# A change to a kernel

A Trainium2 kernel in raw Bass. Each change is traced through the code before it is run; then its result is given, and at the end why.

## The inputs

From the reference program:

~~~python
kernel_name = 'mk_macaron_d1_jaxref_r8_7b21a2'
_drawn_inputs = setup_inputs
def setup_inputs(seed: int=0):
    np.random.seed(seed)
    _w = jnp.asarray
    def _L0_attn_setup():
        import jax, jax.numpy as jnp
        import numpy as np
        HIDDEN = 256
        N_HEADS = 16
        N_KV_HEADS = 4
        HEAD_DIM = 128
        THETA = 10000.0
        MASK_NEG = -2.3819763e+38
        def apply_rotary_emb(x, theta=THETA):
            B, S, H, D = x.shape
            half = D // 2
            freqs = 1.0 / theta ** (jnp.arange(0, D, 2, dtype=jnp.float32) / D)
            ang = jnp.arange(S, dtype=jnp.float32)[:, None] * freqs[None, :]
            cos = jnp.cos(ang)[None, :, None, :]
            sin = jnp.sin(ang)[None, :, None, :]
            xf = x.astype(jnp.float32)
            x1, x2 = (xf[..., :half], xf[..., half:])
            real = x1 * cos - x2 * sin
            imag = x1 * sin + x2 * cos
            return jnp.concatenate([real, imag], axis=-1).astype(x.dtype)
        key = jax.random.key(seed)
        k1, k2, k3 = jax.random.split(key, 3)
        B, S = (2, 256)
        lim_qkv = 1.0 / np.sqrt(HIDDEN)
        lim_o = 1.0 / np.sqrt(N_HEADS * HEAD_DIM)
        x = jax.random.normal(k1, (B, S, HIDDEN), dtype=jnp.float32)
        Wqkv = jax.random.uniform(k2, (HIDDEN, (N_HEADS + 2 * N_KV_HEADS) * HEAD_DIM), minval=-lim_qkv, maxval=lim_qkv, dtype=jnp.float32)
        Wo = jax.random.uniform(k3, (N_HEADS * HEAD_DIM, HIDDEN), minval=-lim_o, maxval=lim_o, dtype=jnp.float32)
        return {'x': x, 'Wqkv': Wqkv, 'Wo': Wo}
    _L0_attn_in = _L0_attn_setup()
    def _L0_ffn_setup():
        import jax, jax.numpy as jnp
        import numpy as np
        B, T, D, F, E, K = (2, 128, 256, 96, 16, 2)
        key = jax.random.key(seed)
        k0, k1, k2, k3, k4 = jax.random.split(key, 5)
        scale = 0.02
        return {'x': jax.random.normal(k0, (B, T, D), dtype=jnp.float32), 'router_w': jax.random.normal(k1, (D, E), dtype=jnp.float32) * scale, 'gate_w': jax.random.normal(k2, (E, D, F), dtype=jnp.float32) * scale, 'up_w': jax.random.normal(k3, (E, D, F), dtype=jnp.float32) * scale, 'down_w': jax.random.normal(k4, (E, F, D), dtype=jnp.float32) * scale}
    _L0_ffn_in = _L0_ffn_setup()
    _d = {'L0_attn_x': _L0_attn_in['x'], 'L0_attn_Wqkv': _L0_attn_in['Wqkv'], 'L0_attn_Wo': _L0_attn_in['Wo'], 'L0_ffn_router_w': _L0_ffn_in['router_w'], 'L0_ffn_gate_w': _L0_ffn_in['gate_w'], 'L0_ffn_up_w': _L0_ffn_in['up_w'], 'L0_ffn_down_w': _L0_ffn_in['down_w']}
    _x0 = _d['L0_attn_x']
    _d['L0_attn_x'] = jax.random.normal(jax.random.fold_in(jax.random.key(seed), 1), (4, 512, 256), dtype=_x0.dtype)
    del _x0
    return _d
def setup_inputs(seed=0):
    import zlib
    import numpy as np
    out = dict(_drawn_inputs(seed))
    spreads = {}
    factors = {'L0_ffn_router_w': 8.0,
     'L0_ffn_gate_w': 7.789,
     'L0_ffn_up_w': 7.719,
     'L0_ffn_down_w': 7.69}
    for name, (base, spread) in spreads.items():
        noise = np.random.default_rng([zlib.crc32(name.encode()), seed]).standard_normal(out[name].shape)
        drawn = base * np.exp(spread * noise) if base else spread * noise
        out[name] = jnp.asarray(drawn.astype(out[name].dtype))
    for name, factor in factors.items():
        out[name] = (out[name] * factor).astype(out[name].dtype)
    return out
~~~

## The kernel

This version passes the check below. Parts that the changes do not touch are left out, as marked.

~~~python
from contextlib import ExitStack
import concourse.bass as bass
import numpy as np
from concourse import mybir
F32 = mybir.dt.float32
F32R = mybir.dt.float32r
BF16 = mybir.dt.bfloat16
I32 = mybir.dt.int32
ALU = mybir.AluOpType
ACT = mybir.ActivationFunctionType
AX_X = mybir.AxisListType.X
P = 128
EPS = 1e-5
class Sizes:
    def __init__(self, x, wqkv, wo, router, gate):
        self.B, self.S, self.D = x
        self.E, _, self.F = gate
        self.EF = self.E * self.F
        self.NC = self.EF // P
        self.T = self.S // P
        self.K = self.D // P
        self.H = wo[0] // P
        self.KV = (wqkv[1] // P - self.H) // 2
        self.G = self.H // self.KV
# ... lines 25 to 29 left out
        self.UA = self.UQ + self.UO
def build(nc, A, z, attn=True, ffn2=True):
    with ExitStack() as ctx:
        program(nc, A, z, ctx, attn, ffn2)
def program(nc, A, z, ctx, attn, ffn2):
    B, S, D, E, T, K, NC, G, KV = z.B, z.S, z.D, z.E, z.T, z.K, z.NC, z.G, z.KV
    def sb(name, shape, dt, at=ctx):
        return at.enter_context(nc.sbuf_tensor("sb_" + name, shape, dt))
    def sem(name):
        return ctx.enter_context(nc.semaphore(name))
# ... lines 40 to 56 left out
    rinv = sb("rinv", [P, 2, G], F32)
    with ExitStack() as own:
        stage = sb("stage", [P, 4, 512], F32, own)
        hh = sb("hh", [P, 2, 512], F32R, own)
        hl = sb("hl", [P, 2, 512], F32R, own)
# ... lines 62 to 73 left out
    ps = ctx.enter_context(nc.psum_tensor("ps", [P, 8, 512], F32))
    GATE, UP, CB, DOWN, MISC, LOG = 0, 1, 2, 3, 5, 7
# ... lines 76 to 83 left out
    cb_done = sem("cb_done")
    down_done = sem("down_done")
    silu_done = sem("silu_done")
    su_done = sem("su_done")
    h_done = sem("h_done")
    hi_done = sem("hi_done")
    lo_done = sem("lo_done")
    stat_step = sem("stat_step")
    xn_done = sem("xn_done")
# ... lines 93 to 101 left out
    combT_done = sem("combT_done")
    ffn_evac = sem("ffn_evac")
    ffn_back = sem("ffn_back")
    x_done = sem("x_done")
    out_done = sem("out_done")
    comb_zero = sem("comb_zero")
    sems = """aw_lo aw_hi tab_in ax_hi ax_lo axn_done axT_done axf_done proj_done proj_act proj_dve rope_mul rope_sum
        q_hi q_lo s_done nmax_done exp_done norm_done recip_done pt_done pt_hi pt_lo pv_done a_hi a_lo wo_done xadd_done v_hi v_lo refill""".split()
    sm = {n: sem(n) for n in sems}
    aw_in = [sem(f"aw_in{i}") for i in range(2)]
    (aw_lo, aw_hi, tab_in, ax_hi, ax_lo, axn_done, axT_done, axf_done, proj_done, proj_act, proj_dve, rope_mul, rope_sum,
     q_hi, q_lo, s_done, nmax_done, exp_done, norm_done, recip_done, pt_done, pt_hi, pt_lo, pv_done, a_hi, a_lo, wo_done,
     xadd_done, v_hi, v_lo, refill) = (sm[n] for n in sems)
    UB = KV * T
    PB = KV * T * (T + 1) // 2
    SBANK, TBANK, OBANK, WBANK, JBANK = 0, 3, 5, 6, 7
    def tiles_before(k):
        g, i = divmod(k, T)
        return g * T * (T + 1) // 2 + i * (i + 1) // 2
    def bank_of(m):
        return SBANK + (1 if m == UB * G - 1 else m % 3)
    def bank_before(m):
        M = UB * G
        return next(d for d in range(1, 9) if bank_of((m - d) % M) == bank_of(m % M))
    KCOL, VCOL = G, G + 1
    TASKS = {0: [("mid", KCOL)], 1: [("mid", 0)], 2: [("mid", 1), ("end", 2)], 3: [("mid", 3), ("end", VCOL)]}
    LN_AT = 11
    order = [(k, place, col) for k in range(UB) for place in ("mid", "end") for pl, col in
             ([(p_, c_) for p_, c_ in TASKS[k % T] if p_ == place] + ([("end", -1 - kk) for kk in range(K)] if k == LN_AT and place == "end" else []))]
    JN = len(order)
    def task_count(k, place, col):
        more, k = divmod(k, UB)
        n = order.index((k, place, col))
        before = order[:n]
        dv = sum(c >= 0 for _, _, c in before)
        vs = sum(c == VCOL for _, _, c in before)
        full_dv, full_vs = sum(c >= 0 for _, _, c in order), KV
        first = (K + G + 2, G + 2, 1)
        return (first[0] + more * JN + n, first[1] + more * full_dv + dv,
                first[1] - 1 + more * (full_dv - full_vs) + dv - vs, first[2] + more * full_vs + vs)
    JB = JN, (G + 2) * KV, (G + 1) * KV, KV
    def set_base(g):
        return 24 if g % 2 == 0 else 0
    def q_at(g, h, part):
        return wF[:, set_base(g) + 2 * h + part]
    def k_at(g, part):
        return wF[:, set_base(g) + 2 * G + part]
    def v_at(g, part):
        return wF[:, set_base(g) + 2 * G + 2 + part]
    def pT_at(n, part):
        return wF[:, 12 + 2 * (n % 4) + part]
    def a_at(k, part):
        return wF[:, 20 + 2 * (k % 2) + part]
    def qkv_w(g, col, k, part):
        at = (col % 2) * D + k * P
        return wA[:, 2 * (3 * g + col // 2) + part, at:at + P]
    def wo_w(g, h, part):
        hq = G * g + h
        at = (hq % 2) * D
        return wA[:, 2 * (z.UQ + hq // 2) + part, at:at + D]
    SCALE = float(P) ** -0.5
    HP = P // 2
    AU = z.UA // B
    FIRST = [KCOL, *range(G), VCOL]
    LAST_GROUP = UB - T
    def tasks_at(k, which):
        return [(place, col) for kk, place, col in order
                if kk == k % UB and which and (which is True or (kk < LAST_GROUP and col >= 0))]
    def run_steps(eng, step):
        step(0, 0, True, False, True)
        step(0, 1, True, True, True)
        with eng.Fori(0, B - 1) as b:
            for k in range(2, UB + 2):
                step(b, k, True, True, True)
        for k in range(2, UB):
            step(B - 1, k, True, True, "own")
        step(B - 1, UB, False, True, False)
        step(B - 1, UB + 1, False, False, False)
    def ffn_w(turn, u, part):
        return wF[:, 2 * u + part] if turn == 0 or u >= z.UG else wA[:, 2 * u + part]
    def gu_w(wt, c, which, k, part):
        at = (2 * which + k) * P
        return wt[:, 2 * c + part, at:at + P]
    def down_w(wt, base, c, k, part):
        at = (c % 2) * D + k * P
        return wt[:, 2 * (base + c // 2) + part, at:at + P]
    chain = {"n": 0, "loop": 0}
    block = ctx.enter_context(nc.Block())
    N1 = B
    @block.sync
    def _(sp):
        for b in range(B):
            if b == 1:
                sp.dma_start(ident[:], A["ident"]).then_inc(const_in, 16)
                sp.dma_start(router[:], A["router"]).then_inc(const_in, 16)
                sp.dma_start(revidx[:], A["revidx"]).then_inc(const_in, 16)
                sp.dma_start(identb[:], A["identb"]).then_inc(const_in, 16)
                sp.dma_start(expand[:], A["expand"]).then_inc(const_in, 16)
                sp.dma_start(causal[:], A["causal"]).then_inc(const_in, 16)
            sp.dma_start(x[:, b], A["x"][b]).then_inc(x_in, 16)
            if b == 0:
                for u in range(4):
                    sp.dma_start(stage[:, u], A["wffn"][u]).then_inc(raw_in[u], 16)
        for u in range(4, z.UF):
            sp.wait_ge(w_lo_p if u % 2 else w_lo_d, (u - 4) // 2 + 1)
            sp.dma_start(stage[:, u % 4], A["wffn"][u]).then_inc(raw_in[u % 4], 16)
        if attn:
            sp.wait_ge(w_lo_d, z.UF // 2)
            sp.wait_ge(w_lo_p, z.UF // 2)
            with sp.Fori(0, B) as b:
                for j in range(AU):
                    sp.wait_ge(aw_lo, b * AU + max(j - 1, 0))
                    sp.dma_start(stage[:, j % 2], A["wattn"][bass.ds(b * AU + j, 1)].rearrange("a p c -> p (a c)"))\
                      .then_inc(aw_in[j % 2], 16)
            sp.wait_ge(down_done, B * NC)
            sp.wait_ge(lo_done, B * NC)
            sp.dma_start(cos[:], A["cos"]).then_inc(tab_in, 16)
            sp.dma_start(sin[:], A["sin"]).then_inc(tab_in, 16)
        if ffn2:
            sp.wait_ge(xadd_done, B * UB)
            sp.dma_start(expand[:], A["expand"]).then_inc(refill, 16)
            for u in range(z.UF):
                if u >= 4:
                    sp.wait_ge(w_lo_p if u % 2 else w_lo_d, z.UF // 2 + (u - 4) // 2 + 1)
                sp.dma_start(stage[:, u % 4], A["wffn"][u]).then_inc(raw_in[u % 4], 16)
            for b in range(B):
                sp.wait_ge(x_done, N1 + b + 1)
                sp.dma_start(A["out"][b], x[:, b]).then_inc(out_done, 16)
        else:
            for b in range(B):
                sp.wait_ge(xadd_done, B * UB) if attn else sp.wait_ge(x_done, b + 1)
                sp.dma_start(A["out"][b], x[:, b]).then_inc(out_done, 16)
        sp.wait_ge(out_done, 16 * B)
    @block.scalar
    def _(act):
        def weights_hi(turn, u):
            act.wait_ge(raw_in[u % 4], 16 * (u // 4 + 1 + turn * len(range(u % 4, z.UF, 4))))
            nc.scalar.activation(ffn_w(turn, u, 0), stage[:, u % 4], ACT.Copy).then_inc(w_hi, 1)
        def attn_w_hi(b, j):
            act.wait_ge(aw_in[j % 2], 16 * (len(range(j % 2, AU, 2)) * b + j // 2 + 1))
            dst = wA[:, 2 * (AU * b + j)] if type(b) is int else \
                wA[:, bass.ds((b * AU + j) * 2, 1)].rearrange("p a c -> p (a c)")
            nc.scalar.activation(dst, stage[:, j % 2], ACT.Copy).then_inc(aw_hi, 1)
        def xf_copy(n):
            act.wait_ge(xnT_done, n + 1)
            nc.scalar.activation(xf[:], ps[:, MISC:MISC + 2], ACT.Copy).then_inc(xf_done, 1)
        def x_hi(n):
            for k in range(K):
                nc.scalar.activation(xh[:, k], xf[:, k], ACT.Copy).then_inc(xh_done, 1)
        def logit_exp(n):
            act.wait_ge(lshift_done, n + 1)
            nc.scalar.activation(lg[:, 1], lg[:, 0], ACT.Exp).then_inc(lexp_done, 1)
        def combT_copy(n):
            act.wait_ge(combT_ps, n + 1)
            nc.scalar.activation(combT[:], ps[:, LOG].bitcast(BF16)[:, 0:S], ACT.Copy).then_inc(combT_done, 1)
        def silu(n, c):
            cc = n * NC + c
            act.wait_ge(gate_done, cc + 1)
            if not (type(n) is int and cc < 2):
                act.wait_ge(lo_done, cc - 1)
            nc.scalar.activation(stage[:, 2 + c % 2], ps[:, GATE], ACT.Silu).then_inc(silu_done, 1)
        def h_hi(n, c):
            cc = n * NC + c
            act.wait_ge(h_done, cc + 1)
            if not (type(n) is int and cc < 2):
                act.wait_ge(down_done, cc - 1)
            nc.scalar.activation(hh[:, c % 2], stage[:, 2 + c % 2], ACT.Copy).then_inc(hi_done, 1)
        def first(n):
            xf_copy(n)
            act.wait_ge(xf_done, n + 1)
            x_hi(n)
            logit_exp(n)
            combT_copy(n)
        def batch(turn, n, last):
            for c in range(1, NC + 1):
                if c < NC or not last:
                    if c == NC:
                        act.wait_ge(up_done, (n + 1) * NC)
                        act.wait_ge(xf_done, n + 2)
                        x_hi(n + 1)
                        act.wait_ge(cb_done, (n + 1) * NC)
                        combT_copy(n + 1)
                    silu(n, c) if c < NC else silu(n + 1, 0)
                    h_hi(n, c) if c < NC else h_hi(n + 1, 0)
                if turn == 0 and attn and c % 2 and c // 2 < AU:
                    attn_w_hi(n, c // 2)
                if c == 4 and not last:
                    act.wait_ge(logit_done, n + 1)
                    act.wait_ge(xl_done, n + 1)
                    xf_copy(n + 1)
                if c == 7 and not last:
                    logit_exp(n + 1)
            act.wait_ge(down_done, (n + 1) * NC)
            nc.scalar.activation(work[:], ps[:, DOWN:DOWN + 2], ACT.Copy, scale=0.5).then_inc(ffn_evac, 1)
        def ffn(n0):
            first(n0)
            silu(n0, 0)
            h_hi(n0, 0)
            with act.Fori(n0, n0 + B - 1) as n:
                batch(n0 // B, n, False)
            batch(n0 // B, n0 + B - 1, True)
        def ax_copy(b, kk, n):
            act.wait_ge(proj_done, n + 1)
            if not (type(b) is int and b < 0):
                act.wait_ge(ax_lo, K * (b + 1))
            nc.scalar.activation(xf[:, kk], ps[:, JBANK], ACT.Copy).then_inc(proj_act, 1)
        def ax_his(b):
            for kk in range(K):
                nc.scalar.activation(xh[:, kk], xf[:, kk], ACT.Copy).then_inc(ax_hi, 1)
        def task(b, k, place, col, counts=None):
            c = counts or [JB[i] * b + v for i, v in enumerate(task_count(k, place, col))]
            if col < 0:
                return ax_copy(b, -1 - col, c[0])
            g = k // T + 1
            act.wait_ge(proj_done, c[0] + 1)
            if col == VCOL:
                if k >= 0:
                    act.wait_ge(pv_done, b * PB + tiles_before(g * T - T))
                nc.scalar.activation(v_at(g, 0), ps[:, JBANK], ACT.Copy).then_inc(proj_act, 1)
                return
            act.wait_ge(q_lo, c[2])
            act.wait_ge(proj_dve, c[1] + 1)
            scale = 1.0 if col == KCOL else SCALE
            nc.scalar.activation(ropeB[0:HP], ps[HP:P, JBANK], ACT.Copy, scale=scale)
            nc.scalar.activation(ropeB[HP:P], ps[0:HP, JBANK], ACT.Copy, scale=scale).then_inc(proj_act, 1)
        def rope_hi(b, k, place, col, counts=None):
            c = counts or [JB[i] * b + v for i, v in enumerate(task_count(k, place, col))]
            g = k // T + 1
            act.wait_ge(rope_sum, c[2] + 1)
            if k >= 0:
                act.wait_ge(s_done, b * UB * G + (g - 1) * T * G)
            dst = k_at(g, 0) if col == KCOL else q_at(g, col, 0)
            nc.scalar.activation(dst, ropeA[:], ACT.Copy).then_inc(q_hi, 1)
        def exp(b, k, h):
            i = k % T
            m = b * UB * G + k * G + h
            act.wait_ge(nmax_done, m + 1)
            if not (type(b) is int and b == 0 and k < 2):
                act.wait_ge(pt_done, b * PB + tiles_before(k - 1))
            nc.scalar.activation(prob[k % 2][:, h, 0:(i + 1) * P], ps[:, bank_of((k * G + h) % (UB * G)), 0:(i + 1) * P],
                                 ACT.Exp, bias=nmax[:, k % 2, h:h + 1], accum_out=ssum[:, k % 2, h:h + 1]).then_inc(exp_done, 1)
        def pt_his(b, k, j):
            n = b * PB + tiles_before(k) + j
            act.wait_ge(pt_done, n + 1)
            if not (type(b) is int and b == 0 and tiles_before(k) + j < 4):
                act.wait_ge(pv_done, b * PB + max(tiles_before(k) + j - 3, 0))
            nc.scalar.activation(pT_at(tiles_before(k) + j, 0), ps[:, TBANK + (tiles_before(k) + j) % 2], ACT.Copy).then_inc(pt_hi, 1)
        def a_his(b, k):
            act.wait_ge(pv_done, b * PB + tiles_before(k + 1))
            if not (type(b) is int and b == 0 and k < 2):
                act.wait_ge(wo_done, b * UB + k - 1)
            nc.scalar.activation(a_at(k, 0), ps[:, OBANK], ACT.Copy).then_inc(a_hi, 1)
        def step(b, k, scores, values, tasks):
            i, ip = k % T, (k - 1) % T
            jobs = tasks_at(k, tasks)
            if k % UB == LAST_GROUP and tasks is True:
                act.wait_ge(proj_done, JN * (b + k // UB) + task_count(LAST_GROUP - 1, "end", VCOL)[0] + 1)
                act.wait_ge(proj_act, JN * (b + k // UB) + task_count(LN_AT, "end", -K)[0] + 1)
                ax_his(b)
            for h in range(G):
                if scores:
                    exp(b, k, h)
                if h >= 1 and values and h - 1 <= ip:
                    pt_his(b, k - 1, h - 1)
                if h == 1:
                    for place, col in jobs:
                        if place == "mid":
                            task(b, k, place, col)
            if values and ip >= G - 1:
                pt_his(b, k - 1, G - 1)
            for place, col in jobs:
                if place == "mid":
                    rope_hi(b, k, place, col)
            if values:
                a_his(b, k - 1)
            for place, col in jobs:
                if place == "end":
                    task(b, k, place, col)
            for place, col in jobs:
                if place == "end" and 0 <= col < VCOL:
                    rope_hi(b, k, place, col)
        def attention():
            act.wait_ge(down_done, B * NC)
            act.wait_ge(lo_done, B * NC)
            for kk in range(K):
                ax_copy(-1, kk, kk)
            act.wait_ge(proj_act, K)
            ax_his(0)
            for n, col in enumerate(FIRST):
                task(0, -1, "", col, counts=[K + n, n, n, 0])
                if col != VCOL:
                    rope_hi(0, -1, "", col, counts=[K + n, n, n, 0])
            run_steps(act, step)
        for u in range(z.UF):
            weights_hi(0, u)
# ... lines 397 to 406 left out
    def _(dve):
        def link(ins):
            ins.then_inc(stat_step, 1)
            chain["n"] += 1
            dve.wait_ge(stat_step, chain["n"] + chain["loop"])
        def norm(n, b):
            for t in range(T):
                norm_stats(b, t)
            rsqrt_start()
            for _ in range(3):
                rsqrt_step()
            for t in range(T):
                ins = nc.vector.tensor_scalar(work[:, t * D:(t + 1) * D], xb(b, t), mv[:, 0, t:t + 1], rs[:, 1, t:t + 1],
                                              ALU.subtract, ALU.mult)
            ins.then_inc(xn_done, 1)
        def xb(b, t):
            return x[:, b, t] if type(b) is int else x[:, bass.ds(b, 1), t].rearrange("p a d -> p (a d)")
        def x_lo(n):
            for k in range(K):
                dve.wait_ge(xh_done, K * n + k + 1)
                nc.vector.tensor_tensor(xl[:, k], xf[:, k], xh[:, k].bitcast(F32), ALU.subtract).then_inc(xl_done, 1)
        def bc(a):
            return a.rearrange("p (t o) -> p t o", o=1).broadcast_to([P, T, E])
        rev = revidx[:].rearrange("p (o e) -> p o e", o=1).broadcast_to([P, T, E])
        def route_shift(n):
            dve.wait_ge(logit_done, n + 1)
            L = ps[:, LOG, 0:T * E].rearrange("p (t e) -> p t e", t=T)
            link(nc.vector.tensor_reduce(lm[:, 0], L, AX_X, ALU.max))
            nc.vector.tensor_tensor(lg[:, 0], L, bc(lm[:, 0]), ALU.subtract).then_inc(lshift_done, 1)
        def pick(e, m, eq, oh):
            link(nc.vector.tensor_reduce(m, e, AX_X, ALU.max))
            link(nc.vector.tensor_tensor(eq, e, bc(m), ALU.is_ge))
            link(nc.vector.tensor_tensor(eq, eq, rev, ALU.mult))
            link(nc.vector.tensor_reduce(lm[:, 2], eq, AX_X, ALU.max))
            link(nc.vector.tensor_tensor(oh, eq, bc(lm[:, 2]), ALU.is_ge))
        def route_first(n):
            dve.wait_ge(lexp_done, n + 1)
            pick(lg[:, 1], lm[:, 0], lg[:, 2], lg[:, 3])
            link(nc.vector.scalar_tensor_tensor(lg[:, 0], lg[:, 3], -4.0, lg[:, 1], ALU.mult, ALU.add))
        def route_second(n):
            pick(lg[:, 0], lm[:, 1], lg[:, 2], lg[:, 4])
        def route_parts(n):
            link(nc.vector.tensor_tensor(lg[:, 3], lg[:, 3], lg[:, 4], ALU.add))
            link(nc.vector.tensor_tensor(lg[:, 3], lg[:, 3], lg[:, 1], ALU.mult))
            link(nc.vector.tensor_tensor(lm[:, 3], lm[:, 0], lm[:, 1], ALU.add))
            link(nc.vector.reciprocal(lm[:, 3], lm[:, 3]))
            link(nc.vector.tensor_tensor(lg[:, 0], lg[:, 3], bc(lm[:, 3]), ALU.mult))
            link(nc.vector.tensor_copy(comb[:, :, 0:E], lg[:, 0]))
            link(nc.vector.tensor_tensor(lg[:, 2], lg[:, 0], comb[:, :, 0:E], ALU.subtract))
            link(nc.vector.tensor_copy(comb[:, :, E:2 * E], lg[:, 2]))
            link(nc.vector.tensor_tensor(lg[:, 4], lg[:, 2], comb[:, :, E:2 * E], ALU.subtract))
            nc.vector.tensor_copy(comb[:, :, 2 * E:3 * E], lg[:, 4]).then_inc(comb_done, 1)
        def norm_stats(b, t):
            nc.vector.bn_stats(stats[:, t], xb(b, t)).then_inc(stat_step, 1)
            chain["n"] += 1
# ... lines 462 to 478 left out
        def rsqrt_step():
            v, y, a, b2 = rs[:, 0], rs[:, 1], rs[:, 2], rs[:, 3]
            link(nc.vector.tensor_tensor(a, y, y, ALU.mult))
            link(nc.vector.scalar_tensor_tensor(b2, a, -0.5, v, ALU.mult, ALU.mult))
            link(nc.vector.scalar_tensor_tensor(y, b2, 1.5, y, ALU.add, ALU.mult))
        def normalise(b):
            for t in range(T):
                ins = nc.vector.tensor_scalar(work[:, t * D:(t + 1) * D], xb(b, t), mv[:, 0, t:t + 1], rs[:, 1, t:t + 1],
                                              ALU.subtract, ALU.mult)
            ins.then_inc(axn_done, 1)
        def ax_los(b):
            for kk in range(K):
                dve.wait_ge(ax_hi, K * b + kk + 1)
                nc.vector.tensor_tensor(xl[:, kk], xf[:, kk], xh[:, kk].bitcast(F32), ALU.subtract).then_inc(ax_lo, 1)
        def task(b, k, place, col, counts=None):
            if col < 0:
                return
            c = counts or [JB[i] * b + v for i, v in enumerate(task_count(k, place, col))]
            g = k // T + 1
            if col == VCOL:
                dve.wait_ge(proj_act, c[0] + 1)
                nc.vector.tensor_tensor(v_at(g, 1), ps[:, JBANK], v_at(g, 0).bitcast(F32), ALU.subtract).then_inc(proj_dve, 1)
                return
            dve.wait_ge(proj_done, c[0] + 1)
            dve.wait_ge(q_lo, c[2])
            nc.vector.scalar_tensor_tensor(ropeA[:], ps[:, JBANK], 1.0 if col == KCOL else SCALE, cos[:],
                                           ALU.mult, ALU.mult).then_inc(proj_dve, 1)
        def maximum(b, k, h):
            i = k % T
            m = b * UB * G + k * G + h
            dve.wait_ge(s_done, m + 1)
            if not (type(b) is int and b == 0 and k < 2):
                dve.wait_ge(exp_done, m - 2 * G + 1)
            nc.vector.tensor_reduce(nmax[:, k % 2, h:h + 1], ps[:, bank_of((k * G + h) % (UB * G)), 0:(i + 1) * P],
                                    AX_X, ALU.max, negate=True).then_inc(nmax_done, 1)
        def pt_los(b, k, j):
            n = b * PB + tiles_before(k) + j
            dve.wait_ge(pt_hi, n + 1)
            nc.vector.tensor_tensor(pT_at(tiles_before(k) + j, 1), ps[:, TBANK + (tiles_before(k) + j) % 2],
                                    pT_at(tiles_before(k) + j, 0).bitcast(F32), ALU.subtract).then_inc(pt_lo, 1)
        def divide(b, k):
            i = k % T
            dve.wait_ge(exp_done, b * UB * G + (k + 1) * G)
            nc.vector.reciprocal(rinv[:, k % 2], ssum[:, k % 2]).then_inc(recip_done, 1)
            dve.wait_ge(recip_done, b * UB + k + 1)
            for h in range(G):
                p = prob[k % 2][:, h, 0:(i + 1) * P]
                ins = nc.vector.tensor_scalar(p, p, rinv[:, k % 2, h:h + 1], None, ALU.mult)
            ins.then_inc(norm_done, 1)
        def a_los(b, k):
            dve.wait_ge(a_hi, b * UB + k + 1)
            nc.vector.tensor_tensor(a_at(k, 1), ps[:, OBANK], a_at(k, 0).bitcast(F32), ALU.subtract).then_inc(a_lo, 1)
        def x_add(b, k):
            dve.wait_ge(wo_done, b * UB + k + 1)
            if not (type(b) is int and b == 0 and k == 0):
                dve.wait_ge(xadd_done, b * UB + k)
            xs = xb(b + k // UB, k % T)
            nc.vector.tensor_tensor(xs, xs, ps[:, WBANK, 0:D], ALU.add).then_inc(xadd_done, 1)
        def step(b, k, scores, values, tasks):
            i, ip = k % T, (k - 1) % T
            jobs = tasks_at(k, tasks)
            if k % UB == LAST_GROUP and tasks is True:
                dve.wait_ge(proj_done, JN * (b + k // UB) + task_count(LAST_GROUP - 1, "end", VCOL)[0] + 1)
                ax_los(b + 1)
            for h in range(G):
                if scores:
                    maximum(b, k, h)
                if h == 0 and k >= 2:
                    x_add(b, k - 2)
                if h >= 1 and values and h - 1 <= ip:
                    pt_los(b, k - 1, h - 1)
                if h == 1:
                    for place, col in jobs:
                        if place == "mid":
                            task(b, k, place, col)
            if values and ip >= G - 1:
                pt_los(b, k - 1, G - 1)
            if scores:
                divide(b, k)
            if values:
                a_los(b, k - 1)
            for place, col in jobs:
                if place == "end":
                    task(b, k, place, col)
            if tasks is True and LN_AT - 6 <= k < LN_AT:
                n = k - (LN_AT - 6)
                if n < T:
                    norm_stats(b + 1, n)
                elif n == T:
                    rsqrt_start()
                    rsqrt_step()
                else:
                    rsqrt_step()
                    rsqrt_step()
                    dve.wait_ge(proj_done, JN * b + K)
                    normalise(b + 1)
        def attention():
            dve.wait_ge(down_done, B * NC)
            dve.wait_ge(lo_done, B * NC)
            dve.wait_ge(tab_in, 32)
            dve.wait_ge(x_done, B)
            for t in range(T):
                norm_stats(0, t)
            rsqrt_start()
            for _ in range(3):
                rsqrt_step()
            normalise(0)
            ax_los(0)
            for n, col in enumerate(FIRST):
                task(0, -1, "", col, counts=[K + n, n, n, 0])
            chain["loop"] = 0
            step(0, 0, True, False, True)
            step(0, 1, True, True, True)
            per, PER2 = chain["n"], T + 9 + 9
            with dve.Fori(0, B - 1) as b:
                chain["loop"] = b * PER2
                for k in range(2, UB + 2):
                    step(b, k, True, True, True)
            assert chain["n"] - per == PER2
            chain["n"] += (B - 2) * PER2
            chain["loop"] = 0
            for k in range(2, UB):
                step(B - 1, k, True, True, "own")
            step(B - 1, UB, False, True, False)
            step(B - 1, UB + 1, False, False, False)
        def h(n, c):
            cc = n * NC + c
            s = stage[:, 2 + c % 2]
            dve.wait_ge(silu_done, cc + 1)
            dve.wait_ge(up_done, cc + 1)
            nc.vector.tensor_tensor(s, s, ps[:, UP], ALU.mult).then_inc(su_done, 1)
            dve.wait_ge(su_done, cc + 1)
            dve.wait_ge(cb_done, cc + 1)
            nc.vector.tensor_tensor(s, s, ps[:, CB], ALU.mult).then_inc(h_done, 1)
        def first(n, b):
            norm(n, b)
            x_lo(n)
            route_shift(n)
            route_first(n)
            route_second(n)
            route_parts(n)
        def batch(n, b, last):
            for c in range(1, NC + 1):
                if c < NC or not last:
                    if c == NC:
                        dve.wait_ge(up_done, (n + 1) * NC)
                        x_lo(n + 1)
                    h(n, c) if c < NC else h(n + 1, 0)
                if not last:
                    if c == 2:
                        if not (type(n) is int and n == 0):
                            dve.wait_ge(ffn_back, n)
                        norm(n + 1, b + 1)
                    if c == 6:
                        route_shift(n + 1)
                    if c == 7:
                        route_first(n + 1)
                    if c == 8:
                        route_second(n + 1)
                    if c == 9:
                        dve.wait_ge(combT_ps, n + 1)
                        route_parts(n + 1)
            dve.wait_ge(ffn_back, n + 1)
            xs = x[:, b].rearrange("p t d -> p (t d)") if type(b) is int else \
                x[:, bass.ds(b, 1)].rearrange("p a t d -> p (a t d)")
            nc.vector.tensor_tensor(xs, xs, ps[:, MISC:MISC + 2].rearrange("p a c -> p (a c)"), ALU.add).then_inc(x_done, 1)
        def ffn(n0):
            first(n0, 0)
            h(n0, 0)
            per = chain["n"]
            with dve.Fori(0, B - 1) as b:
                chain["loop"] = b * PER
                batch(b + n0, b, False)
            assert chain["n"] - per == PER, chain["n"] - per
            chain["n"] += (B - 2) * PER
            chain["loop"] = 0
            batch(n0 + B - 1, B - 1, True)
        PER = T + 9 + 9 + 1 + 6 + 5 + 9
        nc.vector.memset(comb[:], 0.0).then_inc(comb_zero, 1)
# ... lines 658 to 660 left out
        def weights_lo(turn):
            for u in range(0, z.UF, 2):
                dve.wait_ge(w_hi, turn * z.UF + u + 1)
                nc.vector.tensor_tensor(ffn_w(turn, u, 1), stage[:, u % 4], ffn_w(turn, u, 0).bitcast(F32), ALU.subtract)\
                  .then_inc(w_lo_d, 1)
        weights_lo(0)
        ffn(0)
        if attn:
            attention()
        if ffn2:
            dve.wait_ge(xadd_done, B * UB)
            dve.wait_ge(refill, 16)
            nc.vector.memset(comb[:], 0.0).then_inc(comb_zero, 1)
            dve.wait_ge(comb_zero, 2)
            weights_lo(1)
            ffn(B)
    @block.gpsimd
    def _(pool):
        def h_lo(n, c):
            cc = n * NC + c
            pool.wait_ge(hi_done, cc + 1)
            if not (type(n) is int and cc < 2):
                pool.wait_ge(down_done, cc - 1)
            nc.gpsimd.tensor_tensor(hl[:, c % 2], stage[:, 2 + c % 2], hh[:, c % 2].bitcast(F32), ALU.subtract).then_inc(lo_done, 1)
        def batch(turn, n, last):
            for c in range(1, NC + (0 if last else 1)):
                h_lo(n, c) if c < NC else h_lo(n + 1, 0)
                if turn == 0 and attn and c % 2 and c // 2 < AU:
                    attn_w_lo(n, c // 2)
        def attn_w_lo(b, j):
            pool.wait_ge(aw_hi, b * AU + j + 1)
            at = (b * AU + j) * 2
            hi, lo = (wA[:, at + q] if type(b) is int else wA[:, bass.ds(at + q, 1)].rearrange("p a c -> p (a c)") for q in (0, 1))
            nc.gpsimd.tensor_tensor(lo, stage[:, j % 2], hi.bitcast(F32), ALU.subtract).then_inc(aw_lo, 1)
        def ffn(n0):
            h_lo(n0, 0)
            with pool.Fori(n0, n0 + B - 1) as n:
                batch(n0 // B, n, False)
            batch(n0 // B, n0 + B - 1, True)
        def weights_lo(turn):
            for u in range(1, z.UF, 2):
                pool.wait_ge(w_hi, turn * z.UF + u + 1)
                nc.gpsimd.tensor_tensor(ffn_w(turn, u, 1), stage[:, u % 4], ffn_w(turn, u, 0).bitcast(F32), ALU.subtract)\
                  .then_inc(w_lo_p, 1)
        def rope(b, k, place, col, counts=None):
# ... lines 706 to 708 left out
            g = k // T + 1
            pool.wait_ge(proj_act, c[0] + 1)
            nc.gpsimd.tensor_tensor(ropeB[:], ropeB[:], sin[:], ALU.mult).then_inc(rope_mul, 1)
            pool.wait_ge(rope_mul, c[2] + 1)
            pool.wait_ge(proj_dve, c[1] + 1)
            nc.gpsimd.tensor_tensor(ropeA[:], ropeA[:], ropeB[:], ALU.add).then_inc(rope_sum, 1)
            pool.wait_ge(q_hi, c[2] + 1)
            hi, lo = (k_at(g, q) if col == KCOL else q_at(g, col, q) for q in (0, 1))
            nc.gpsimd.tensor_tensor(lo, ropeA[:], hi.bitcast(F32), ALU.subtract).then_inc(q_lo, 1)
        def step(b, k, scores, values, tasks):
            for place, col in tasks_at(k, tasks):
                rope(b, k, place, col)
        weights_lo(0)
        ffn(0)
        if attn:
            pool.wait_ge(tab_in, 32)
            for n, col in enumerate(FIRST):
                rope(0, -1, "", col, counts=[K + n, n, n, 0])
            run_steps(pool, step)
        if ffn2:
            weights_lo(1)
            ffn(B)
    @block.tensor
    def _(pe):
        def mm(out, lhsT, rhs, start, stop, **kw):
            return nc.tensor.matmul(out, lhsT, rhs, start=start, stop=stop, **kw)
        def transposes(n):
            pe.wait_ge(xn_done, n + 1)
            for k in range(K):
                for t in range(T):
                    ins = nc.tensor.transpose(ps[:, MISC + k, t * P:(t + 1) * P],
                                              work[:, t * D + k * P:t * D + (k + 1) * P], ident[:])
            ins.then_inc(xnT_done, 1)
        def route(n):
            pe.wait_ge(xf_done, n + 1)
            for t in range(T):
                for k in range(K):
                    ins = mm(ps[:, LOG, t * E:(t + 1) * E], xf[:, k, t * P:(t + 1) * P], router[:, k], k == 0, k == K - 1)
            ins.then_inc(logit_done, 1)
        def comb_transposes(n):
            pe.wait_ge(comb_done, n + 1)
            for t in range(T):
                ins = nc.tensor.transpose(ps[:, LOG].bitcast(BF16)[:, t * P:(t + 1) * P], comb[:, t], identb[:])
            ins.then_inc(combT_ps, 1)
        def gate_up(wt, n, c):
            cc = n * NC + c
            for which, bank, free, done in ((0, GATE, silu_done, gate_done), (1, UP, su_done, up_done)):
                if not (type(n) is int and cc == 0):
                    pe.wait_ge(free, cc)
                if c == 0:
                    pe.wait_ge(xh_done, K * n + K)
                o = ps[:, bank]
                for k in range(K):
                    mm(o, gu_w(wt, c, which, k, 0), xh[:, k], k == 0, False)
                    mm(o, gu_w(wt, c, which, k, 1), xh[:, k], False, False)
                if c == 0:
                    pe.wait_ge(xl_done, K * n + K)
                for k in range(K):
                    ins = mm(o, gu_w(wt, c, which, k, 0), xl[:, k], False, k == K - 1)
                ins.then_inc(done, 1)
            if not (type(n) is int and cc == 0):
                pe.wait_ge(h_done, cc)
            if c == 0:
                pe.wait_ge(combT_done, n + 1)
            mm(ps[:, CB], expand[:, c * P:(c + 1) * P], combT[:], True, True).then_inc(cb_done, 1)
        def down(wt, base, n, c):
            cc = n * NC + c
            pe.wait_ge(lo_done, cc + 1)
            if c == 0 and not (type(n) is int and n == 0):
                pe.wait_ge(ffn_evac, n)
            for k in range(K):
                o = ps[:, DOWN + k]
                mm(o, down_w(wt, base, c, k, 0), hh[:, c % 2], c == 0, False)
                mm(o, down_w(wt, base, c, k, 1), hh[:, c % 2], False, False)
                ins = mm(o, down_w(wt, base, c, k, 0), hl[:, c % 2], False, c == NC - 1)
            ins.then_inc(down_done, 1)
        def batch(wt, wd, base, n, last):
            for c in range(1, NC + 1):
                if c < NC:
                    gate_up(wt, n, c)
                elif not last:
                    comb_transposes(n + 1)
                    gate_up(wt, n + 1, 0)
                down(wd, base, n, c - 1)
                if not last:
                    if c == 3:
                        if not (type(n) is int and n == 0):
                            pe.wait_ge(x_done, n)
                        transposes(n + 1)
                    if c == 5:
                        pe.wait_ge(combT_done, n + 1)
                        route(n + 1)
            pe.wait_ge(ffn_evac, n + 1)
            for t in range(T):
                for k in range(K):
                    at = (t % 2) * D + k * P
                    ins = nc.tensor.transpose(ps[:, MISC + t // 2, at:at + P], work[:, k * S + t * P:k * S + (t + 1) * P], ident[:])
            ins.then_inc(ffn_back, 1)
        def ffn(wt, wd, base, n0):
            transposes(n0)
            route(n0)
            comb_transposes(n0)
            gate_up(wt, n0, 0)
            with pe.Fori(n0, n0 + B - 1) as n:
                batch(wt, wd, base, n, False)
            batch(wt, wd, base, n0 + B - 1, True)
        def bank_free(c):
            pe.wait_ge(proj_act, c[0])
            pe.wait_ge(proj_dve, c[1])
        def ax_transposes(b, kk, c):
            pe.wait_ge(axn_done, b + 1)
            bank_free(c)
            for t in range(T):
                ins = nc.tensor.transpose(ps[:, JBANK, t * P:(t + 1) * P], work[:, t * D + kk * P:t * D + (kk + 1) * P], ident[:])
            ins.then_inc(proj_done, 1)
        def task(b, k, place, col, counts=None):
            c = counts or [JB[i] * b + v for i, v in enumerate(task_count(k, place, col))]
            if col < 0:
                return ax_transposes(b + 1, -1 - col, c)
            bank_free(c)
            g = (k // T + 1) % KV
            bx = b + (k // T + 1) // KV
            pe.wait_ge(ax_lo, K * bx + K)
            if col == VCOL:
                for t in range(T):
                    o, tok = ps[:, JBANK, t * P:(t + 1) * P], slice(t * P, (t + 1) * P)
                    for kk in range(K):
                        mm(o, xh[:, kk, tok], qkv_w(g, col, kk, 0), kk == 0, False)
                        mm(o, xh[:, kk, tok], qkv_w(g, col, kk, 1), False, False)
                        ins = mm(o, xl[:, kk, tok], qkv_w(g, col, kk, 0), False, kk == K - 1)
            else:
                o = ps[:, JBANK]
                for kk in range(K):
                    mm(o, qkv_w(g, col, kk, 0), xh[:, kk], kk == 0, False)
                    mm(o, qkv_w(g, col, kk, 1), xh[:, kk], False, False)
                    ins = mm(o, qkv_w(g, col, kk, 0), xl[:, kk], False, kk == K - 1)
            ins.then_inc(proj_done, 1)
        def scores_of(b, k, h):
            g, i = divmod(k, T)
            m = k * G + h
            if not (type(b) is int and b == 0 and m < 3):
                pe.wait_ge(exp_done, b * UB * G + m - bank_before(m) + 1)
            if h == 0 and i == 0:
# ... lines 852 to 855 left out
            rows = slice(i * P, (i + 1) * P)
            mm(o, q_at(g, h, 0)[:, rows], k_at(g, 0)[:, 0:(i + 1) * P], True, False)
            mm(o, q_at(g, h, 0)[:, rows], k_at(g, 1)[:, 0:(i + 1) * P], False, False)
            mm(o, q_at(g, h, 1)[:, rows], k_at(g, 0)[:, 0:(i + 1) * P], False, False)
            mm(o[:, rows], identb[:], causal[:], False, True).then_inc(s_done, 1)
        def prob_transposes(b, k, j):
            tb = tiles_before(k) + j
            pe.wait_ge(norm_done, b * UB + k + 1)
            if not (type(b) is int and b == 0 and tb < 2):
                pe.wait_ge(pt_lo, b * PB + tb - 1)
            for h in range(G):
                ins = nc.tensor.transpose(ps[:, TBANK + tb % 2, h * P:(h + 1) * P], prob[k % 2][:, h, j * P:(j + 1) * P], ident[:])
            ins.then_inc(pt_done, 1)
        def values_of(b, k, j):
            g, i = divmod(k, T)
            tb = tiles_before(k) + j
            pe.wait_ge(pt_lo, b * PB + tb + 1)
            if j == 0:
                if not (type(b) is int and b == 0 and k == 0):
                    pe.wait_ge(a_lo, b * UB + k)
                if i == 0:
# ... lines 877 to 880 left out
            mm(o, v_at(g, 1)[:, keys], pT_at(tb, 0), False, False)
            mm(o, v_at(g, 0)[:, keys], pT_at(tb, 1), False, j == i).then_inc(pv_done, 1)
        def project(b, k):
            g = (k // T) % KV
            pe.wait_ge(a_lo, b * UB + k + 1)
            if not (type(b) is int and b == 0 and k == 0):
                pe.wait_ge(xadd_done, b * UB + k)
            o = ps[:, WBANK, 0:D]
            for h in range(G):
                rows = slice(h * P, (h + 1) * P)
                mm(o, a_at(k, 0)[:, rows], wo_w(g, h, 0), h == 0, False)
                mm(o, a_at(k, 0)[:, rows], wo_w(g, h, 1), False, False)
                ins = mm(o, a_at(k, 1)[:, rows], wo_w(g, h, 0), False, h == G - 1)
            ins.then_inc(wo_done, 1)
        def step(b, k, scores, values, tasks):
            ip = (k - 1) % T
            jobs = tasks_at(k, tasks)
            if k >= 2:
                project(b, k - 2)
            for h in range(G):
                if scores:
                    scores_of(b, k, h)
                if h >= 1 and values and h - 1 <= ip:
                    prob_transposes(b, k - 1, h - 1)
                if h >= 2 and values and h - 2 <= ip:
                    values_of(b, k - 1, h - 2)
                if h == 1:
                    for place, col in jobs:
                        if place == "mid":
                            task(b, k, place, col)
            if values:
                if ip >= G - 1:
                    prob_transposes(b, k - 1, G - 1)
                for j in (G - 2, G - 1):
                    if j <= ip:
                        values_of(b, k - 1, j)
            for place, col in jobs:
                if place == "end":
                    task(b, k, place, col)
        def attention():
            pe.wait_ge(x_done, B)
            pe.wait_ge(aw_lo, z.UA)
            for kk in range(K):
                ax_transposes(0, kk, [kk, 0])
            for n, col in enumerate(FIRST):
                task(0, -1, "", col, counts=[K + n, n, n, 0])
            run_steps(pe, step)
        pe.wait_ge(const_in, 96)
        pe.wait_ge(w_lo_d, z.UF // 2)
# ... lines 930 to 937 left out
def layouts(L0_attn_x, L0_attn_Wqkv, L0_attn_Wo, L0_ffn_router_w, L0_ffn_gate_w, L0_ffn_up_w, L0_ffn_down_w):
# ... lines 939 to 943 left out
    B, S, D, T, K, H, KV, G = z.B, z.S, z.D, z.T, z.K, z.H, z.KV, z.G
# ... lines 945 to 958 left out
    return z, {
        "x": np.ascontiguousarray(x.reshape(B, T, P, D).transpose(0, 2, 1, 3)),
        "wffn": np.ascontiguousarray(np.concatenate([gu, dn])),
        "wattn": np.ascontiguousarray(np.concatenate([qkv, won])),
        "router": np.ascontiguousarray(rw.reshape(K, P, z.E).transpose(1, 0, 2)),
        "revidx": np.tile(np.arange(z.E, 0, -1, dtype=f), (P, 1)),
# ... lines 965 to 971 left out
def kernel(**inputs):
    import concourse.bacc as bacc
    from concourse.bass_utils import run_bass_kernel_spmd
    z, arrays = layouts(**inputs)
    arrays = {f"in_{name}": a for name, a in arrays.items()}
    nc = bacc.Bacc("TRN2", target_bir_lowering=False, num_devices=1)
    dram = {name[3:]: nc.dram_tensor(name, a.shape, mybir.dt.from_np(a.dtype), kind="ExternalInput").ap()
            for name, a in arrays.items()}
    dram["out"] = nc.dram_tensor("out_y", (z.B, P, z.T, z.D), F32, kind="ExternalOutput").ap()
    build(nc, dram, z)
    y = run_bass_kernel_spmd(nc, [arrays], core_ids=[0]).results[0]["out_y"]
    return y.transpose(0, 2, 1, 3).reshape(z.B, z.S, z.D)
~~~

## The check

Each version is built for the chip and then run in the instruction-level simulator with its race detector on. The run must end, and the outputs must be finite and agree with the reference within bounds. A version can fail by a data race, a semaphore race, a deadlock, NaN or inf, wrong values, a read of memory that it has not written, or a refusal by the build. The simulator fills memory that was never written with NaN and refuses most reads of bytes that still belong to an earlier tile. The race detector takes semaphore waits and drains, with what follows from them, as order. Queue order serves between TensorE's matmuls and transposes, except in the row-tile case below; on another engine it does not order a compute instruction's write after an earlier compute instruction's read, whatever the distance. It also counts as data races, when nothing orders them, two engines on one PSUM bank and 32-partition quadrant, reads included; two matmuls from different row tiles of one tiling mode into one bank and quadrant; and two Pool instructions in which different Q7 cores both read or both write the same 16 partitions, the cores being counted from each operand's start partition. A wait on an engine's compute instruction covers its earlier compute instructions. Most reads of SBUF or PSUM bytes last written under another tensor's name are refused, padding included.

## Change 1, to the kernel above

~~~diff
--- before.py
+++ after.py
@@ -163,17 +163,18 @@
     HP = P // 2
     AU = z.UA // B
     FIRST = [KCOL, *range(G), VCOL]
+    PEEL = 3
     LAST_GROUP = UB - T
     def tasks_at(k, which):
         return [(place, col) for kk, place, col in order
                 if kk == k % UB and which and (which is True or (kk < LAST_GROUP and col >= 0))]
     def run_steps(eng, step):
-        step(0, 0, True, False, True)
-        step(0, 1, True, True, True)
+        for k in range(PEEL):
+            step(0, k, True, k > 0, True)
         with eng.Fori(0, B - 1) as b:
-            for k in range(2, UB + 2):
+            for k in range(PEEL, UB + PEEL):
                 step(b, k, True, True, True)
-        for k in range(2, UB):
+        for k in range(PEEL, UB):
             step(B - 1, k, True, True, "own")
         step(B - 1, UB, False, True, False)
         step(B - 1, UB + 1, False, False, False)
@@ -208,7 +209,11 @@
         if attn:
             sp.wait_ge(w_lo_d, z.UF // 2)
             sp.wait_ge(w_lo_p, z.UF // 2)
-            with sp.Fori(0, B) as b:
+            for j in range(AU):
+                if j >= 2:
+                    sp.wait_ge(aw_lo, j - 1)
+                sp.dma_start(stage[:, j % 2], A["wattn"][j]).then_inc(aw_in[j % 2], 16)
+            with sp.Fori(1, B) as b:
                 for j in range(AU):
                     sp.wait_ge(aw_lo, b * AU + max(j - 1, 0))
                     sp.dma_start(stage[:, j % 2], A["wattn"][bass.ds(b * AU + j, 1)].rearrange("a p c -> p (a c)"))\
@@ -258,13 +263,13 @@
             cc = n * NC + c
             act.wait_ge(gate_done, cc + 1)
             if not (type(n) is int and cc < 2):
-                act.wait_ge(lo_done, cc - 1)
+                act.wait_ge(lo_done, n * NC + max(c - 1, 1))
             nc.scalar.activation(stage[:, 2 + c % 2], ps[:, GATE], ACT.Silu).then_inc(silu_done, 1)
         def h_hi(n, c):
             cc = n * NC + c
             act.wait_ge(h_done, cc + 1)
             if not (type(n) is int and cc < 2):
-                act.wait_ge(down_done, cc - 1)
+                act.wait_ge(down_done, n * NC + max(c - 1, 1))
             nc.scalar.activation(hh[:, c % 2], stage[:, 2 + c % 2], ACT.Copy).then_inc(hi_done, 1)
         def first(n):
             xf_copy(n)
@@ -316,7 +321,7 @@
             act.wait_ge(proj_done, c[0] + 1)
             if col == VCOL:
                 if k >= 0:
-                    act.wait_ge(pv_done, b * PB + tiles_before(g * T - T))
+                    act.wait_ge(pv_done, b * PB + max(tiles_before(g * T - T), 1))
                 nc.scalar.activation(v_at(g, 0), ps[:, JBANK], ACT.Copy).then_inc(proj_act, 1)
                 return
             act.wait_ge(q_lo, c[2])
@@ -329,7 +334,7 @@
             g = k // T + 1
             act.wait_ge(rope_sum, c[2] + 1)
             if k >= 0:
-                act.wait_ge(s_done, b * UB * G + (g - 1) * T * G)
+                act.wait_ge(s_done, b * UB * G + max((g - 1) * T * G, 1))
             dst = k_at(g, 0) if col == KCOL else q_at(g, col, 0)
             nc.scalar.activation(dst, ropeA[:], ACT.Copy).then_inc(q_hi, 1)
         def exp(b, k, h):
@@ -344,7 +349,7 @@
             n = b * PB + tiles_before(k) + j
             act.wait_ge(pt_done, n + 1)
             if not (type(b) is int and b == 0 and tiles_before(k) + j < 4):
-                act.wait_ge(pv_done, b * PB + max(tiles_before(k) + j - 3, 0))
+                act.wait_ge(pv_done, b * PB + max(tiles_before(k) + j - 3, 1))
             nc.scalar.activation(pT_at(tiles_before(k) + j, 0), ps[:, TBANK + (tiles_before(k) + j) % 2], ACT.Copy).then_inc(pt_hi, 1)
         def a_his(b, k):
             act.wait_ge(pv_done, b * PB + tiles_before(k + 1))
@@ -587,17 +592,17 @@
             for n, col in enumerate(FIRST):
                 task(0, -1, "", col, counts=[K + n, n, n, 0])
             chain["loop"] = 0
-            step(0, 0, True, False, True)
-            step(0, 1, True, True, True)
+            for k in range(PEEL):
+                step(0, k, True, k > 0, True)
             per, PER2 = chain["n"], T + 9 + 9
             with dve.Fori(0, B - 1) as b:
                 chain["loop"] = b * PER2
-                for k in range(2, UB + 2):
+                for k in range(PEEL, UB + PEEL):
                     step(b, k, True, True, True)
             assert chain["n"] - per == PER2
             chain["n"] += (B - 2) * PER2
             chain["loop"] = 0
-            for k in range(2, UB):
+            for k in range(PEEL, UB):
                 step(B - 1, k, True, True, "own")
             step(B - 1, UB, False, True, False)
             step(B - 1, UB + 1, False, False, False)
@@ -626,8 +631,6 @@
                     h(n, c) if c < NC else h(n + 1, 0)
                 if not last:
                     if c == 2:
-                        if not (type(n) is int and n == 0):
-                            dve.wait_ge(ffn_back, n)
                         norm(n + 1, b + 1)
                     if c == 6:
                         route_shift(n + 1)
@@ -680,7 +683,7 @@
             cc = n * NC + c
             pool.wait_ge(hi_done, cc + 1)
             if not (type(n) is int and cc < 2):
-                pool.wait_ge(down_done, cc - 1)
+                pool.wait_ge(down_done, n * NC + max(c - 1, 1))
             nc.gpsimd.tensor_tensor(hl[:, c % 2], stage[:, 2 + c % 2], hh[:, c % 2].bitcast(F32), ALU.subtract).then_inc(lo_done, 1)
         def batch(turn, n, last):
             for c in range(1, NC + (0 if last else 1)):
@@ -774,8 +777,6 @@
         def down(wt, base, n, c):
             cc = n * NC + c
             pe.wait_ge(lo_done, cc + 1)
-            if c == 0 and not (type(n) is int and n == 0):
-                pe.wait_ge(ffn_evac, n)
             for k in range(K):
                 o = ps[:, DOWN + k]
                 mm(o, down_w(wt, base, c, k, 0), hh[:, c % 2], c == 0, False)
@@ -792,8 +793,6 @@
                 down(wd, base, n, c - 1)
                 if not last:
                     if c == 3:
-                        if not (type(n) is int and n == 0):
-                            pe.wait_ge(x_done, n)
                         transposes(n + 1)
                     if c == 5:
                         pe.wait_ge(combT_done, n + 1)
~~~

### Trace

1. The hunks in order:
 - `PEEL = 3` and `run_steps`: attention steps 0 to 2 stand before the loop, and the loop runs k = 3..18. All attention buffers and semaphores are touched.
 - `sp`: batch 0 of the `wattn` loads is unrolled, touching `stage[:, 0:2]`, `aw_in` and `aw_lo`.
 - `silu`: the `lo_done` threshold changes from `cc - 1` to `n * NC + max(c - 1, 1)`.
 - `h_hi`: the same rewrite on `down_done`.
 - ScalarE `task` (VCOL), `rope_hi` and `pt_his`: floors of 1 on `pv_done` and `s_done`.
 - VectorE attention: the same peel.
 - VectorE `batch`: the `ffn_back` wait before `norm(n + 1, b + 1)` goes (`work`).
 - Pool `h_lo`: the same rewrite on `down_done`.
 - PE `down`: the `ffn_evac` wait goes (DOWN banks 3, 4).
 - PE `batch`: the `x_done` wait before `transposes(n + 1)` goes (MISC banks 5, 6).

2. Sizes from the inputs: B = 4, S = 512, D = 256, E = 16, F = 96. Hence EF = 1536, NC = 12, T = 4, K = 2, H = 16, KV = 4, G = 4, UB = 16 and PB = 40. The `UQ`/`UO` lines are left out. The indexing `3 * g + col // 2` and `hq // 2` gives 12 + 8 = 20 units, so AU = 5.

3. Peel: does the DVE chain count survive it? `assert chain["n"] - per == PER2` wants 4 + 18 = 22. The normalisation work runs for k in 5..10, which lies inside both 2..17 and 3..18, so the count is unchanged. Indices past the turn: k = 18 gives `prob[0]`, as k = 2 does. `tiles_before(18)` = 40 + 3, and 40 is a multiple of both 4 and 2, so `pT_at` and the TBANK parity agree. `x_add(b, 16)` takes `xb(b + 1, 0)`. The last part starts at k = 3 with b = 3, directly after loop trip b = 2 ended on k = 18. `LAST_GROUP` = 12 is met once per trip. The sequence of steps is the same, and parts of `scores_of` and `values_of` are left out.

4. The first loop trip at k = 3 with b = 0 in a register now passes guards that test `type(b) is int`. `exp` waits for `exp`'s own `pt_done >= tiles_before(2)` = 3, which the transposes of steps 1 and 2 supply. `maximum` waits for `exp_done >= 12 - 8 + 1` = 5, supplied by step 1. Nothing blocks here.

5. `sp` loads: the old first trip waited for `aw_lo` at 0, 0, 1, 2, 3. The unrolled form waits at nothing, nothing, 1, 2, 3. For b = 1, j = 0 the wait is `aw_lo >= 5`, so slot 0 (last used by j = 4) is free. `aw_in[0]` receives three loads per batch, matching `len(range(0, 5, 2))` on ScalarE. `A["wattn"][j]` is indexed as `A["wffn"][u]` is. The two slots' loads never overlap on one semaphore, since j = 2 waits for `aw_lo >= 1`.

6. `silu`, with chunk c of batch n as cc = 12n + c. `h_lo` increments `lo_done` once per chunk, so chunk cc brings it to cc + 1.
 - For c = 1, n = 0 in a register: the old threshold was 0, the new one is 1. Chunk 0's `h_lo` comes from `h_lo(n0, 0)` and does not depend on chunk 1, so it is met.
 - For c = 2: `max(1, 1)` = 1, equal to cc - 1.
 - For c = 11: 10, equal to cc - 1.
 - For c = 0, reached by `silu(n, c) if c < NC else silu(n + 1, 0)`: the old threshold was 12(n + 1) - 1. The new one is 12(n + 1) + max(-1, 1) = 12(n + 1) + 1.

7. Can `lo_done` reach that before the call at c = NC of the first trip, n = 0? The call is `silu(1, 0)` with a register n, so `type(n) is int` is false and the wait is emitted. It demands `lo_done >= 13`. Chunks 0..11 bring the count to 12. The thirteenth increment is `h_lo(n + 1, 0)` on Pool, which begins with `pool.wait_ge(hi_done, cc + 1)`, that is `hi_done >= 13`.

8. Who supplies `hi_done` 13? Only `h_hi(n + 1, 0)`, which ScalarE issues after the same `silu(n + 1, 0)`. It waits for `h_done >= 13`, and VectorE's `h(1, 0)` waits for `silu_done >= 13`, which the blocked ACTIVATE would give. The circle is `silu` → `lo_done` 13 → `h_lo` → `hi_done` 13 → `h_hi` → `silu`. No other line increments `lo_done`; the left-out ranges contain semaphore declarations and the ends of the blocks. ScalarE's queue is strict FIFO per the Trainium skill's PSUM page, so `h_hi` cannot pass the waiting `silu`.

9. The same form in `h_hi` and Pool's `h_lo` at c = 0 asks `down_done >= 13`. PE's `down` of chunk 12 itself starts with `pe.wait_ge(lo_done, cc + 1)`, so these two waits close circles of their own.

10. Floors of 1 in attention: VCOL at k = 3 waits `pv_done >= 1`, given by `values_of(0, 0)` in step 1. `rope_hi` at k = 0 waits `s_done >= 1`, which `exp(0, 0, 0)` on the same queue already needed through `nmax_done`. `pt_his` for tile j = 0 in step k = 3, called with `k - 1` = 2, waits for 1 in place of 0, also given in step 1. All three are satisfiable.

11. Removed `ffn_back` wait: VectorE's batch n - 1 ends with `dve.wait_ge(ffn_back, n + 1)` at its own n, which is the removed threshold n for batch n. PE's reads of `work` are therefore finished before `norm` overwrites it. For n = 4 the last batch of turn 0 waited for 4.

12. Removed `ffn_evac` wait: PE waits `pe.wait_ge(ffn_evac, n + 1)` before the closing transposes of each batch, ahead of the next batch's `down`. ScalarE's read of banks 3 and 4 is done by then.

13. Removed `x_done` wait: `transposes(n + 1)` waits `xn_done >= n + 2`. That increment sits on a VectorE compute instruction issued after the batch n - 1 addition that reads MISC, and a wait on an engine's compute instruction covers its earlier compute instructions. Banks 5 and 6 stay ordered.

14. Weighing: the peel, the load unrolling, the floors and the three removals hold. The c = 0 threshold is one that no schedule can meet, and it is reached in the first feed-forward batch, before attention or any output. Earlier work carries only equal or stronger waits, or removals closed above, so a race is not expected first. The forecast is a hang, with ScalarE waiting for `lo_done` 13 while it stands at 12.

Verdict before the run: it deadlocks (chance of passing: 2 in 100).

### Result

The version deadlocked.

~~~text
DeadlockException: Deadlock detected!
simulate(): machine quiescent with 22 timeline(s) still parked — deadlock:
  Core 0: ACT waits for PL, PL waits for ACT.
  The program has branches, so an instruction said to be still to come may never run.
  Core 0: ACT is stuck at I-453 (Activation, kernel.py:267): lo_done (Sem117) is 12 and must be >= 13. PL I-4923 (TensorT
~~~

## Trying a fix

Steps 6 to 8: ScalarE's I-453 is `silu(1, 0)`, held at `lo_done` 12 for 13. The message is cut inside the Pool line. The floor may raise only c = 1; c = 0 needs `cc - 1` again, also at both `down_done` waits of step 9.

~~~diff
--- before.py
+++ after.py
@@ -264,5 +264,5 @@
             act.wait_ge(gate_done, cc + 1)
             if not (type(n) is int and cc < 2):
-                act.wait_ge(lo_done, n * NC + max(c - 1, 1))
+                act.wait_ge(lo_done, cc if c == 1 else cc - 1)
             nc.scalar.activation(stage[:, 2 + c % 2], ps[:, GATE], ACT.Silu).then_inc(silu_done, 1)
         def h_hi(n, c):
@@ -270,5 +270,5 @@
             act.wait_ge(h_done, cc + 1)
             if not (type(n) is int and cc < 2):
-                act.wait_ge(down_done, n * NC + max(c - 1, 1))
+                act.wait_ge(down_done, cc if c == 1 else cc - 1)
             nc.scalar.activation(hh[:, c % 2], stage[:, 2 + c % 2], ACT.Copy).then_inc(hi_done, 1)
         def first(n):
@@ -684,5 +684,5 @@
             pool.wait_ge(hi_done, cc + 1)
             if not (type(n) is int and cc < 2):
-                pool.wait_ge(down_done, n * NC + max(c - 1, 1))
+                pool.wait_ge(down_done, cc if c == 1 else cc - 1)
             nc.gpsimd.tensor_tensor(hl[:, c % 2], stage[:, 2 + c % 2], hh[:, c % 2].bitcast(F32), ALU.subtract).then_inc(lo_done, 1)
         def batch(turn, n, last):
~~~

At c = 0 the first trip asks for 11, the count that frees the reused slot of chunk 10. At c = 1 the floor of 1 stays, and `h_lo` and `down` of chunk 0 supply it without chunk 1. Chunks 2 to 11 keep `cc - 1`. The hang hid the attention peel and the removed waits; printed lines order them, and only left-out lines of `scores_of` and `values_of` leave some risk. Chance of passing: 91 in 100.

The patched version passed the check.

The simulator run confirms that the version ends and agrees with the reference; it was not run on a chip. The patch cures the fault: only c = 0 goes back to `cc - 1`, and the change's floor at c = 1 stays, with its stricter wait in later batches. The peel, unrolled loads and removed waits stay too. The two `down_done` edits mend step 9's circles, but no run tested either alone. The try's "without chunk 1" holds for `h_lo` only: on PE, `down` of chunk 0 is queued behind `gate_up` of chunk 1, whose waits ask only for chunk 0, so no circle arises.

## Why change 1 failed

The rule, from the code: a wait must not need an increment that only follows it.

Before the change, `cc - 1` at c = 0 asked only for the chunk two earlier, the last user of the slot `c % 2`. Its `h_lo` or `down` could finish without the instruction that waited.

A chip would hang too (not run): the dependencies are circular, and the Trainium skill's PSUM page makes ScalarE strict FIFO.

The trace in hindsight. The forecast was right. Steps 6 to 8 decided it, and their circle holds: the message confirms the count and that ACT and PL wait for each other. Step 8 describes the left-out ranges too narrowly, since some lie inside function bodies such as `scores_of`; the reported count of 12 agrees that nothing there had raised `lo_done`. Step 9's further circles on `down_done` are in the printed code but were not reached; the patched version has neither.

The patched version keeps the peel, the unrolled loads, the attention floors and the three removed waits, so its pass agrees with what steps 3 to 5 and 10 to 13 argued, though it tests none of them alone. Step 2 inferred 20 units and AU = 5 because `UQ` and `UO` are left out; step 3 noted left-out parts of `scores_of` and `values_of`.

To carry over. When a floor is put on the chunk part of a semaphore threshold, evaluate it at every chunk for which the wait is emitted, chunk 0 of a later batch included, whether the batch number is a register or an integer: a clamp meant for one chunk can raise another chunk's wait above every increment that does not depend on it.
